# A change to a kernel

A Trainium2 kernel in raw Bass. Each change is traced through the code before it is run; then its result is given, and at the end why.

## The inputs

The reference program's inputs, by name, type and shape:

~~~text
L0_attn_X: float32 [1, 1024, 256]
L0_attn_Wq: float32 [256, 256]
L0_attn_Wk: float32 [256, 64]
L0_attn_Wv: float32 [256, 64]
L0_attn_Wo: float32 [256, 256]
L0_ffn_gate_weight: float32 [16, 256]
L0_ffn_expert_bias: float32 [16]
L0_ffn_gate_proj: float32 [16, 128, 256]
L0_ffn_up_proj: float32 [16, 128, 256]
L0_ffn_down_proj: float32 [16, 256, 128]
L0_ffn_shared_gate: float32 [128, 256]
L0_ffn_shared_up: float32 [128, 256]
L0_ffn_shared_down: float32 [256, 128]
L0_c: float32 [1, 256]
L0_wmod: float32 [256, 1536]
L1_attn_Wq: bfloat16 [4, 256, 256]
L1_attn_bq: bfloat16 [4, 256]
L1_attn_Wk: bfloat16 [4, 256, 256]
L1_attn_bk: bfloat16 [4, 256]
L1_attn_Wv: bfloat16 [4, 256, 256]
L1_attn_bv: bfloat16 [4, 256]
L1_attn_Wo: bfloat16 [4, 256, 256]
L1_attn_bo: bfloat16 [4, 256]
L1_ffn_gate_w: float32 [64, 256]
L1_ffn_gate_bias: float32 [64]
L1_ffn_w1: float32 [64, 64, 256]
L1_ffn_w2: float32 [64, 256, 64]
L1_ffn_shared_up: float32 [256, 256]
L1_ffn_shared_down: float32 [256, 256]
L1_c: float32 [1, 256]
L1_wmod: float32 [256, 1536]
~~~

## The kernel

This version passes the check below. Parts that the changes do not touch are left out, as marked.

~~~python
import concourse.bass as bass
from concourse import mybir
from concourse.alu_op_type import AluOpType as ALU
from contextlib import ExitStack
import numpy as np
F32 = mybir.dt.float32
F32R = mybir.dt.float32r
BF16 = mybir.dt.bfloat16
ACT = mybir.ActivationFunctionType
AX = mybir.AxisListType
P = 128
T = 1024
D = 256
NJ = T // P
NC = D // P
HALF = 512
NH = T // HALF
BANKS = 8
EPS = 1e-5
HEADS, KV_HEADS, DH = 32, 8, 8
GQ = HEADS // KV_HEADS
# ... lines 22 to 24 left out
BIG = 3.0e38
E0, G0, TOPG0, K0, SCALE0 = 16, 4, 2, 4, 2.5
E1, G1, TOPG1, K1, SCALE1 = 64, 8, 4, 6, 2.5
LAYERS = 4
class Order:
    def __init__(self, eng, sem):
        self.eng, self.sem, self.done, self.peak = eng, sem, 0, 0
    def mark(self, ins):
        ins.then_inc(self.sem, 1)
        self.done = self.done + 1
        return ins
    def settle(self):
        self.eng.wait_ge(self.sem, self.done)
    def link(self, ins):
        self.mark(ins)
        self.settle()
class Chip:
    def __init__(self, nc, ctx):
        self.nc, self.ctx = nc, ctx
        self.ps = ctx.enter_context(nc.psum_tensor("ps", [P, BANKS, HALF], F32))
        self.xT = self.sb("xT", [P, NC, T])
        self.h_hi = self.sb("h_hi", [P, NC, T], F32R)
        self.h_lo = self.sb("h_lo", [P, NC, T], F32R)
        self.ident = self.sb("ident", [P, P])
        self.mods = [self.sb(f"mod{i}", [P, 12]) for i in range(2)]
        self.norm_sems = [self.sem("ln_" + s) for s in ("tok", "var", "sd", "rstd", "xna", "xnd", "back", "hi", "hf", "ord")]
        self.norms = 0
        self.warm, self.warmed = self.sb("warm", [P, 16]), 0
    def sb(self, name, shape, dt=F32, ctx=None):
        return (ctx or self.ctx).enter_context(self.nc.sbuf_tensor(name, shape, dt))
    def sem(self, name):
        return self.ctx.enter_context(self.nc.semaphore(name))
    def keep_busy(self, bank, n):
        for _ in range(n):
            self.nc.tensor.matmul(self.ps[:, bank, :], self.ident[:], self.xT[:, 0, 0:HALF], start=True, stop=True)
# ... lines 60 to 64 left out
class Modulation:
    loaded = False
    def __init__(self, nc, chip, ctx, layer, c_cols, wmod):
        n = f"mo{layer}_"
        self.nc, self.chip, self.mod, self.c_cols, self.wmod = nc, chip, chip.mods[layer], c_cols, wmod
        self.w = chip.sb(n + "w", [P, NC, 6 * D], ctx=ctx)
# ... lines 71 to 78 stand in the diff
    def split(self, pool):
        pass
    def activate(self, act):
        act.wait_ge(self.c_done, 16)
        self.nc.scalar.activation(self.c_act[:], self.c_in[:], ACT.Silu).then_inc(self.act_done, 1)
    def products(self, pe, bank):
        pe.wait_ge(self.act_done, 1)
        pe.wait_ge(self.w_in, 16)
        for m in range(6 * NC):
            for k in range(NC):
# ... lines 89 to 99 stand in the diff
        order.mark(nc.vector.tensor_scalar(scales, scales, 1.0, None, ALU.add))
        order.mark(nc.vector.tensor_scalar(sign, gates, 0.0, None, ALU.is_ge))
        order.link(nc.vector.tensor_scalar(minus, gates, -1.0, None, ALU.mult))
# ... lines 103 to 105 left out
        nc.vector.tensor_tensor(gates, sign, size, ALU.mult).then_inc(self.ready, 1)
        dve.wait_ge(self.ready, 1)
def first_load(nc, chip, x, ident, others):
    with ExitStack() as ctx:
        xt = chip.sb("x_tok", [P, NJ, D], ctx=ctx)
        x_in = [chip.sem(f"fl_x{i}") for i in range(NH)]
        id_in, turned = (chip.sem("fl_" + s) for s in ("id", "turned"))
# ... lines 113 to 115 left out
        def _(sp):
            sp.dma_start(chip.ident[:], ident).then_inc(id_in, 16)
# ... lines 118 to 139 left out
def norm(nc, chip, tag, layer, shift, scale, beside, mod=None):
    n = f"ln{tag}_"
    with ExitStack() as ctx:
        xn = chip.sb(n + "xn", [P, NJ, D], ctx=ctx)
        hf = chip.sb(n + "hf", [P, NH * NC, HALF], ctx=ctx)
# ... lines 145 to 149 left out
        tok_ready, var_ready, sd_ready, rstd_ready, xn_act, xn_dve, back_ready, hi_ready, hf_ready, order_sem = chip.norm_sems
# ... lines 151 to 187 left out
        def _(dve):
# ... lines 189 to 198 left out
            nc.vector.tensor_scalar(var[:], mv[:, :, 1], EPS, None, ALU.add).then_inc(var_ready, 1)
# ... lines 200 to 206 left out
                .then_inc(rstd_ready, 1)
            for j in (2, 3, 6, 7):
                nc.vector.tensor_scalar(xn[:, j, :], chip.ps[:, j // 2, (j % 2) * D:(j % 2 + 1) * D],
# ... lines 210 to 216 stand in the diff
                if i % 2 == 0:
                    dve.wait_ge(back_ready, 2 * k + half + 1)
                    nc.vector.tensor_scalar(hf[:, i + 1, :], chip.ps[:, 4 + i + 1, :],
                                            mod_col(chip, layer, scale, 1), mod_col(chip, layer, shift, 1),
                                            ALU.mult, ALU.add).then_inc(hf_ready, 1)
# ... lines 222 to 251 left out
def three_parts(pe_out, nc, w_hi, w_lo, m_hi, m_lo, chunks, last_inc=None):
# ... lines 253 to 261 left out
    def __init__(self, nc, chip, ctx, wq, wk, wv, rep_q, rep_k, lanes):
        self.nc = nc
        self.sources = (wq, 0, D), (wk, D, D + 64), (wv, D + 64, D + 128)
        self.constants = rep_q, rep_k, lanes
        self.raw = chip.sb("ap_w", [P, NC, D + 2 * 64], ctx=ctx)
        self.wd = [chip.sb(f"ap_wd{i}", [P, NC, 5, 2, 64], F32R, ctx) for i in range(2)]
        self.wv = [chip.sb(f"ap_wv{i}", [P, NC, 64], F32R, ctx) for i in range(2)]
        self.rk = chip.sb("ap_rk", [P, KV_HEADS, P], ctx=ctx)
        self.rk_r = chip.sb("ap_rk_r", [P, KV_HEADS, P], F32R, ctx)
        self.rq = chip.sb("ap_rq", [P, 2, P], ctx=ctx)
        self.lane = chip.sb("ap_lane", [P, 2], ctx=ctx)
        self.w_in, self.c_in, self.w_split, self.r_ready, self.order_sem = (
            chip.sem("ap_" + s) for s in ("w", "c", "split", "r", "sord"))
    def load(self, sp):
        rep_q, rep_k, lanes = self.constants
# ... lines 277 to 282 left out
        nc, order = self.nc, Order(pool, self.order_sem)
        pool.wait_ge(self.w_in, 48)
        wide = [self.raw[:, k, 0:5 * 64].rearrange("p (t n) -> p t n", t=5).unsqueeze(2).to_broadcast([P, 5, 2, 64])
                for k in range(NC)]
# ... lines 287 to 304 left out
    def __init__(self, nc, chip, ctx, weights_ctx, wq, wk, wv, wo, rep_q, rep_k, lanes):
        self.nc, self.chip, self.wo = nc, chip, wo
        self.qT = chip.sb("a_qT", [P, 5, T], F32R, ctx)
        self.krep = chip.sb("a_krep", [P, KV_HEADS, T], F32R, ctx)
        self.vall = chip.sb("a_vall", [P, KV_HEADS, NJ, QUAD], ctx=ctx)
        self.repq_r = chip.sb("a_repq_r", [P, 2, P], F32R, ctx)
        self.id_r = chip.sb("a_id_r", [P, P], F32R, ctx)
        self.out = chip.sb("a_out", [P, NJ, D], ctx=ctx)
        self.kk = [chip.sb(f"a_kk{i}", [P, GQ, T], F32R, ctx) for i in range(2)]
        self.wo_raw = chip.sb("a_wo", [P, NC, D], ctx=ctx)
        self.wo_in, self.zeroed, self.kk_done = (chip.sem("a_" + s) for s in ("wo_in", "zeroed", "kk_done"))
        self.weights = Attention0Weights(nc, chip, weights_ctx, wq, wk, wv, rep_q, rep_k, lanes)
# ... lines 317 to 328 left out
        mm, hi_done, freed, rep_mm, v_mm, rep_a, rep_d, zeroed = (
            chip.sem("ap_" + s) for s in ("mm", "hi", "free", "rmm", "vmm", "ra", "rd", "z"))
# ... lines 331 to 396 left out
    ps = chip.ps
    UNITS, STEPS = KV_HEADS * NH, NJ
    LEAD = 10
    SLOTS, LAG = 4, 2
# ... lines 401 to 412 left out
        m4 = chip.sb("ac_m4", [P, 2, 4, P], F32R, ctx)
        rinv = chip.sb("ac_ri", [P, 2, 4, GQ], ctx=ctx)
        (score_full, score_free, max_full, max_free, m_ready, pv_mm, o_out, zeroed, order_sem) = (
            chip.sem("ac_" + s) for s in ("sful", "sfre", "mful", "mfre", "mrdy", "pv", "out", "zero", "ord"))
# ... lines 417 to 523 left out
            def turn(u):
                pe.wait_ge(o_out, u + 1)
                bank = m_bank(("turn", u))
                for q in range(4):
                    last = nc.tensor.transpose(ps[:, bank, q * P:(q + 1) * P], ot[:, u % 2, q * P:(q + 1) * P],
                                               chip.ident[:])
                last.then_inc(max_full, 1)
# ... lines 531 to 643 left out
def attention0_output(nc, chip, att):
    with ExitStack() as ctx:
        w_raw, out = att.wo_raw, att.out
        w_hi = chip.sb("ao_wh", [P, NC, D], F32R, ctx)
        w_lo = chip.sb("ao_wl", [P, NC, D], F32R, ctx)
        w_split, turned, hi_done, lo_done, mm, order_sem = (
            chip.sem("ao_" + s) for s in ("ws", "turned", "hi", "lo", "mm", "ord"))
        block = ctx.enter_context(nc.Block())
        @block.vector
        def _(dve):
# ... lines 654 to 657 left out
            for i in range(NH * NC):
                half, c = i // NC, i % NC
                cols = slice(half * HALF, (half + 1) * HALF)
# ... lines 661 to 663 left out
            for i in range(NH * NC):
                half, c = i // NC, i % NC
                cols = slice(half * HALF, (half + 1) * HALF)
# ... lines 667 to 677 left out
        def _(pe):
# ... lines 679 to 684 left out
            pe.wait_ge(w_split, 1)
            for i in range(NH * NC):
                half, c = i // NC, i % NC
                cols = slice(half * HALF, (half + 1) * HALF)
                pe.wait_ge(lo_done, (half + 1) * NC)
                three_parts(chip.ps[:, 4 + i, :], nc,
                            lambda k: w_hi[:, k, c * P:(c + 1) * P], lambda k: w_lo[:, k, c * P:(c + 1) * P],
                            lambda k: chip.h_hi[:, k, cols], lambda k: chip.h_lo[:, k, cols],
                            range(NC)).then_inc(mm, 1)
class Router:
    loaded = False
    BANK = 6
    def __init__(self, nc, chip, ctx, tag, gate_w, gate_b, tri, n_experts, n_groups, top_groups, top_k, scaling):
        self.nc, self.chip, self.sources, E, G = nc, chip, (gate_w, gate_b, tri), n_experts, n_groups
        self.E, self.G, self.top_groups, self.top_k, self.scaling = E, G, top_groups, top_k, scaling
        ES, JG = E // G, NJ * G
        n = f"r{tag}_"
# ... lines 702 to 715 stand in the diff
            chip.sem(n + s) for s in ("w", "b", "ws", "so", "lg", "sg", "st", "kp", "cwr", "tu", "rdy", "ord"))
    def load(self, sp):
        gate_w, gate_b, tri = self.sources
        E, G = self.E, self.G
        sp.dma_start(self.raw[:], gate_w.rearrange("(k p) n -> p k n", p=P)).then_inc(self.w_in, 16)
        sp.dma_start(self.bias[:], gate_b.rearrange("(a e) -> a e", a=1).to_broadcast([P, E])).then_inc(self.b_in, 16)
        sp.dma_start(self.tri[:], tri[:, 0:G, 0:G]).then_inc(self.b_in, 16)
    def split(self, pool):
        order = Order(pool, self.split_order)
        pool.wait_ge(self.w_in, 16)
        order.link(self.nc.gpsimd.tensor_copy(self.hi[:], self.raw[:]))
        self.nc.gpsimd.tensor_tensor(self.lo[:], self.raw[:], self.hi[:].bitcast(F32), ALU.subtract)\
            .then_inc(self.w_split, 1)
    def logits(self, pe):
        chip, E = self.chip, self.E
        pe.wait_ge(self.w_split, 1)
        for half in range(NH):
            cols = slice(half * HALF, (half + 1) * HALF)
# ... lines 734 to 737 left out
    def turn_scores(self, pe):
        for j in range(NJ):
            if j % 4 == 0:
                pe.wait_ge(self.sig_done, j // 4 + 1)
            last = self.nc.tensor.transpose(self.chip.ps[:, self.BANK, j * self.E:(j + 1) * self.E],
                                            self.scoreT[:, j * P:(j + 1) * P], self.chip.ident[0:self.E, 0:self.E])
        last.then_inc(self.score_turned, 1)
# ... lines 745 to 752 stand in the diff
        for half in range(NH):
            act.wait_ge(self.logit_mm, half + 1)
# ... lines 755 to 757 left out
    def choose(self, dve, between):
        nc, E, G, top, top_groups, top_k, scaling = (self.nc, self.E, self.G, self.top, self.top_groups,
                                                     self.top_k, self.scaling)
        ES, JG = E // G, NJ * G
        score, biased, bias, tri_t, gsum, gmask, gfill, cmp_a, cmp_b, masked, replaced, best, wsum, winv, cw = (
            self.score, self.biased, self.bias, self.tri, self.gsum, self.gmask, self.gfill, self.cmp_a, self.cmp_b,
# ... lines 764 to 770 stand in the diff
        order.link(tt(biased[:], turned, bias[:].unsqueeze(1).to_broadcast([P, NJ, E]), ALU.add))
        nc.vector.tensor_copy(score[:], turned).then_inc(self.kept, 1)
# ... lines 773 to 785 left out
        other = gsum[:].unsqueeze(2).to_broadcast([P, NJ, G, G])
# ... lines 787 to 790 left out
        between()
        order.link(tt(cmp_a[:], cmp_a[:], cmp_b[:], ALU.max))
# ... lines 793 to 803 stand in the diff
        order.settle()
        between()
# ... lines 806 to 811 left out
        dve.wait_ge(self.kept, 1)
        order.link(tt(masked[:], masked[:], score[:], ALU.mult))
        order.link(nc.vector.tensor_reduce(wsum[:], masked[:], AX.X, ALU.add))
        order.link(ts(wsum[:], wsum[:], 1e-20, None, ALU.add))
# ... lines 816 to 1060 stand in the diff
                    cols = slice(half * HALF, (half + 1) * HALF)
                    nc.vector.scalar_tensor_tensor(chip.xT[:, c, cols], chip.ps[:, c * NH + half, :],
                                                   mod_col(chip, layer, 5, c), chip.xT[:, c, cols], ALU.mult, ALU.add)
class Attention1Weights:
    loaded = False
    SCALE = float(D) ** -0.5
    def __init__(self, nc, chip, ctx, matrices, biases):
        self.nc, self.matrices, self.biases = nc, matrices, biases
        self.raw = chip.sb("b_wraw", [P, 4, NC, D], BF16, ctx)
        self.b_raw = chip.sb("b_braw", [P, 4, LAYERS, NC], BF16, ctx)
        self.w = chip.sb("b_w", [P, 4, NC, D], F32R, ctx)
        self.w_in, self.wo_in, self.b_in, self.w_ready, self.order_sem = (
            chip.sem("b_" + s) for s in ("win", "woin", "bin", "wok", "sord"))
    def load_qkv(self, sp, i):
        for n in range(3):
            sp.dma_start(self.raw[:, n], self.matrices[n][i].rearrange("(k p) n -> p k n", p=P))\
                .then_inc(self.w_in, 16)
    def load_o(self, sp, i):
        sp.dma_start(self.raw[:, 3], self.matrices[3][i].rearrange("(k p) n -> p k n", p=P)).then_inc(self.wo_in, 16)
# ... lines 1080 to 1092 left out
def attention1(nc, chip, weights):
    ps = chip.ps
# ... lines 1095 to 1099 left out
    SLOTS = 3
# ... lines 1101 to 1117 left out
        w_in, wo_in, b_in, w_ready = weights.w_in, weights.wo_in, weights.b_in, weights.w_ready
# ... lines 1119 to 1176 left out
                def turn(j):
                    pe.wait_ge(s_norm, i * NJ + (j + 1))
                    if j == 0:
                        pe.wait_ge(v_los, i * VB + VB)
                    else:
                        pe.wait_ge(t_lo, i * NJ + j)
                    for kt in range(NJ):
                        last = nc.tensor.transpose(ps[:, T_BANK + kt // 4, (kt % 4) * P:(kt % 4 + 1) * P],
                                                   pr[:, j % SLOTS, kt * P:(kt + 1) * P], chip.ident[:])
                    last.then_inc(t_mm, 1)
# ... lines 1187 to 1245 left out
            def keep(blocks, i):
                for n, m, c, half, bank in blocks:
                    act.wait_ge(pj_mm, i * PJ + (n + 1))
                    nc.scalar.activation(qk_hi[:, m, c, halfcols(half)], ps[:, bank, :], ACT.Identity,
                                         bias=b[:, m, c:c + 1]).then_inc(pj_hi, 1)
# ... lines 1251 to 1321 left out
            def low(dst, psum, bias, hi, sem):
                nc.vector.scalar_tensor_tensor(dst, psum, bias, hi.bitcast(F32), ALU.add, ALU.subtract)\
                    .then_inc(sem, 1)
            def keep(blocks, i):
                for n, m, c, half, bank in blocks:
                    dve.wait_ge(pj_hi, i * PJ + (n + 1))
                    low(qk_lo[:, m, c, halfcols(half)], ps[:, bank, :], b[:, m, c:c + 1],
                        qk_hi[:, m, c, halfcols(half)], pj_lo)
# ... lines 1330 to 1428 left out
def store(nc, chip, out):
    with ExitStack() as ctx:
        o = chip.sb("s_o", [P, NJ, D], ctx=ctx)
        turned, kept, stored = (chip.sem("s_" + s) for s in ("turned", "kept", "stored"))
        block = ctx.enter_context(nc.Block())
        dst = out.rearrange("a (j p) d -> p (a j) d", p=P)
# ... lines 1435 to 1443 left out
        def _(dve):
            for b in range(NJ // 2):
                dve.wait_ge(turned, b + 1)
                nc.vector.tensor_copy(o[:, 2 * b:2 * b + 2, :],
                                      chip.ps[:, b, :].rearrange("p (j d) -> p j d", j=2)).then_inc(kept, 1)
        @block.sync
        def _(sp):
            for b in range(2):
                sp.wait_ge(kept, 2 * b + 2)
                sp.dma_start(dst[:, 4 * b:4 * b + 4, :], o[:, 4 * b:4 * b + 4, :]).then_inc(stored, 16)
# ... lines 1454 to 1460 stand in the diff
            with ExitStack() as start:
                att = Attention0(nc, chip, stage, start, wq0, wk0, wv0, wo0, rep_q, rep_k, lanes)
                mod = Modulation(nc, chip, start, 0, c0, wmod0)
                first_load(nc, chip, x, ident, (mod, att))
                norm(nc, chip, "0a", 0, 0, 1, (att,), mod)
                attention0_project(nc, chip, att)
            attention0_core(nc, chip, att)
# ... lines 1468 to 1474 stand in the diff
        with ExitStack() as stage:
            weights = Attention1Weights(nc, chip, stage, (wq1, wk1, wv1, wo1), (bq1, bk1, bv1, bo1))
            norm(nc, chip, "1a", 1, 0, 1, (weights,))
# ... lines 1478 to 1484 stand in the diff
def shape_constants():
    c = {"ident": np.eye(P, dtype=np.float32)}
    rep_q = np.zeros((P, 2, P), np.float32)
    rep_k = np.zeros((P, KV_HEADS, P), np.float32)
# ... lines 1489 to 1495 left out
                    rep_k[64 * k_lo + g * DH + d, g, col] = 1
    lanes = np.zeros((P, 2), np.float32)
# ... lines 1498 to 1506 stand in the diff
        return a.transpose(0, 2, 1).reshape(len(a), NC, P, P).transpose(0, 2, 1, 3).reshape(len(a), P, NC * P)
    last = np.concatenate([s_down[None], down]).transpose(0, 2, 1)
    return np.ascontiguousarray(np.concatenate([first(gate, s_gate), first(up, s_up), last], axis=2))
def squared_weights(w1, w2, s_up, s_down):
    i = w1.shape[1]
    up = np.concatenate([s_up.reshape(-1, i, D), w1]).reshape(-1, P, D)
    up = up.transpose(0, 2, 1).reshape(len(up), NC, P, P).transpose(0, 2, 1, 3).reshape(len(up), P, NC * P)
    down = np.concatenate([s_down.T.reshape(-1, i, D), w2.transpose(0, 2, 1)]).reshape(-1, P, D)
    return np.ascontiguousarray(np.concatenate([up, down], axis=2))
def kernel(**inputs):
# ... lines 1517 to 1519 left out
    cols = lambda v: v.reshape(NC, P).T
# ... lines 1521 to 1542 left out
~~~

## The check

Each version is built for the chip and then run in the instruction-level simulator with its race detector on. The run must end, and the outputs must be finite and agree with the reference within bounds. A version can fail by a data race, a semaphore race, a deadlock, NaN or inf, wrong values, a read of memory that it has not written, or a refusal by the build. The simulator fills memory that was never written with NaN and refuses most reads of bytes that still belong to an earlier tile. The race detector takes semaphore waits and drains, with what follows from them, as order. Queue order serves between TensorE's matmuls and transposes, except in the row-tile case below; on another engine it does not order a compute instruction's write after an earlier compute instruction's read, whatever the distance. It also counts as data races, when nothing orders them, two engines on one PSUM bank and 32-partition quadrant, reads included; two matmuls from different row tiles of one tiling mode into one bank and quadrant; and two Pool instructions in which different Q7 cores both read or both write the same 16 partitions, the cores being counted from each operand's start partition. A wait on an engine's compute instruction covers its earlier compute instructions. Most reads of SBUF or PSUM bytes last written under another tensor's name are refused, padding included.

## Change 1, to the kernel above

~~~diff
--- before.py
+++ after.py
@@ -71,8 +71,9 @@
         self.c_in = chip.sb(n + "c", [P, NC], ctx=ctx)
         self.c_act = chip.sb(n + "ca", [P, NC], ctx=ctx)
         self.tmp = chip.sb(n + "t", [P, 3, 2, NC], ctx=ctx)
-        self.w_in, self.c_done, self.act_done, self.mm_done, self.ready, self.order_sem = (
-            chip.sem(n + s) for s in ("w_in", "c_in", "act", "mm", "ready", "ord"))
+        self.raw = chip.sb(n + "raw", [P, 6 * NC], ctx=ctx)
+        self.w_in, self.c_done, self.act_done, self.mm_done, self.kept, self.ready, self.order_sem = (
+            chip.sem(n + s) for s in ("w_in", "c_in", "act", "mm", "kept", "ready", "ord"))
     def load(self, sp):
         sp.dma_start(self.c_in[:], self.c_cols).then_inc(self.c_done, 16)
         sp.dma_start(self.w[:], self.wmod.rearrange("(k p) n -> p k n", p=P)).then_inc(self.w_in, 16)
@@ -89,11 +90,14 @@
                 last = self.nc.tensor.matmul(self.chip.ps[:, bank, m:m + 1], self.w[:, k, m * P:(m + 1) * P],
                                              self.c_act[:, k:k + 1], start=(k == 0), stop=(k == NC - 1))
         last.then_inc(self.mm_done, 1)
-    def columns(self, dve, bank):
+    def keep(self, act, bank):
+        act.wait_ge(self.mm_done, 1)
+        self.nc.scalar.activation(self.raw[:], self.chip.ps[:, bank, 0:6 * NC], ACT.Copy).then_inc(self.kept, 1)
+    def columns(self, dve, source, done):
         nc, tmp = self.nc, self.tmp
         order = Order(dve, self.order_sem)
-        dve.wait_ge(self.mm_done, 1)
-        order.link(nc.vector.tensor_copy(self.mod[:], self.chip.ps[:, bank, 0:6 * NC]))
+        dve.wait_ge(done, 1)
+        order.link(nc.vector.tensor_copy(self.mod[:], source))
         by_kind = self.mod[:].rearrange("p (w c) -> p w c", c=NC)
         scales, gates = by_kind[:, 1::3, :], by_kind[:, 2::3, :]
         sign, size, minus = (tmp[:, i] for i in range(3))
@@ -210,7 +214,7 @@
                                         mv[:, j, 0:1], rstd[:, j:j + 1], ALU.subtract, ALU.mult)\
                     .then_inc(xn_dve, 1)
             if mod:
-                mod.columns(dve, BANKS - 1)
+                mod.columns(dve, chip.ps[:, BANKS - 1, 0:6 * NC], mod.mm_done)
             for i in range(NH * NC):
                 half, c = i // NC, i % NC
                 cols = slice(half * HALF, (half + 1) * HALF)
@@ -702,14 +706,14 @@
         sb = lambda name, shape, dt=F32: chip.sb(n + name, shape, dt, ctx)
         self.raw, self.hi, self.lo = sb("w", [P, NC, E]), sb("wh", [P, NC, E], F32R), sb("wl", [P, NC, E], F32R)
         self.bias, self.tri = sb("b", [P, E]), sb("tri", [P, G, G])
-        self.cwT = sb("cwT", [P, T], F32R)
+        self.cwT = sb("cwT", [E, T])
         self.score, self.biased = sb("s", [P, NJ, E]), sb("sb", [P, NJ, E])
         self.top = [[sb(f"t{lv}{i}", [P, JG, ES >> (lv + 1)]) for i in range(4)] for lv in range(ES.bit_length() - 1)]
         self.gsum, self.gmask, self.gfill = sb("g", [P, NJ, G]), sb("gm", [P, NJ, G]), sb("gf", [P, NJ, G])
         self.cmp_a, self.cmp_b = sb("ca", [P, NJ, G, G]), sb("cb", [P, NJ, G, G])
         self.masked, self.replaced, self.best = sb("m", [P, NJ, E]), sb("rp", [P, NJ, E]), sb("v8", [P, NJ, 8])
         self.wsum, self.winv = sb("ws", [P, NJ]), sb("wi", [P, NJ])
-        self.cw = sb("cw", [P, NJ, P], F32R)
+        self.cw = sb("cw", [P, NJ, E])
         self.scoreT = sb("sT", [E, T])
         (self.w_in, self.b_in, self.w_split, self.split_order, self.logit_mm, self.sig_done, self.score_turned,
          self.kept, self.cw_ready, self.turned, self.ready, self.order_sem) = (
@@ -745,8 +749,8 @@
     def turn(self, pe):
         pe.wait_ge(self.cw_ready, 1)
         for j in range(NJ):
-            last = self.nc.tensor.transpose(self.chip.ps[:, self.BANK + j // 4, (j % 4) * P:(j % 4 + 1) * P],
-                                            self.cw[:, j, :].bitcast(F32), self.chip.ident[:])
+            last = self.nc.tensor.transpose(self.chip.ps[0:self.E, self.BANK + j // 4, (j % 4) * P:(j % 4 + 1) * P],
+                                            self.cw[:, j, :], self.chip.ident[:])
             if j % 4 == 3:
                 last.then_inc(self.turned, 1)
     def scores(self, act):
@@ -764,7 +768,6 @@
             self.masked, self.replaced, self.best, self.wsum, self.winv, self.cw)
         order = Order(dve, self.order_sem)
         tt, ts = nc.vector.tensor_tensor, nc.vector.tensor_scalar
-        order.mark(nc.vector.memset(cw[:].bitcast(mybir.dt.uint32), 0))
         dve.wait_ge(self.b_in, 32)
         dve.wait_ge(self.score_turned, 1)
         turned = self.chip.ps[:, self.BANK, 0:NJ * E].rearrange("p (j e) -> p j e", j=NJ)
@@ -793,11 +796,11 @@
         order.link(nc.vector.tensor_reduce(gmask[:], cmp_a[:], AX.X, ALU.add))
         order.link(ts(gmask[:], gmask[:], float(top_groups), None, ALU.is_lt))
         between()
-        order.link(ts(gfill[:], gmask[:], BIG, -BIG, ALU.mult, ALU.add))
+        order.link(ts(gfill[:], gmask[:], 2.0, -1.0, ALU.mult, ALU.add))
+        order.link(ts(gfill[:], gfill[:], BIG, None, ALU.mult))
         m4 = masked[:].rearrange("p j (g e) -> p (j g) e", g=G)
         wide = [P, JG, ES]
-        order.link(tt(m4, b, gmask[:].rearrange("p j g -> p (j g)").unsqueeze(2).to_broadcast(wide), ALU.mult))
-        order.link(tt(m4, m4, gfill[:].rearrange("p j g -> p (j g)").unsqueeze(2).to_broadcast(wide), ALU.add))
+        order.link(tt(m4, b, gfill[:].rearrange("p j g -> p (j g)").unsqueeze(2).to_broadcast(wide), ALU.min))
         between()
         for j in range(NJ):
             order.mark(nc.vector.max(best[:, j, :], masked[:, j, :]))
@@ -816,245 +819,280 @@
         order.link(nc.vector.reciprocal(winv[:], wsum[:]))
         order.link(ts(winv[:], winv[:], scaling, None, ALU.mult))
         between()
-        order.link(tt(masked[:], masked[:], winv[:].unsqueeze(2).to_broadcast([P, NJ, E]), ALU.mult))
-        order.link(nc.vector.tensor_copy(cw[:, :, 0:E], masked[:]))
-        order.link(tt(cw[:, :, 64:64 + E], masked[:], cw[:, :, 0:E].bitcast(F32), ALU.subtract))
-        nc.vector.tensor_copy(winv[:], wsum[:]).then_inc(self.cw_ready, 1)
+        tt(cw[:], masked[:], winv[:].unsqueeze(2).to_broadcast([P, NJ, E]), ALU.mult).then_inc(self.cw_ready, 1)
     def keep(self, dve):
         for half in range(NH):
             dve.wait_ge(self.turned, half + 1)
             self.nc.vector.tensor_copy(self.cwT[:, half * HALF:(half + 1) * HALF],
-                                       self.chip.ps[:, self.BANK + half, :]).then_inc(self.ready, 1)
+                                       self.chip.ps[0:self.E, self.BANK + half, :]).then_inc(self.ready, 1)
 class Experts:
     loaded = False
-    SLOTS = 3
-    def __init__(self, nc, chip, ctx, tag, source, gated, n_plain, e2):
-        self.nc, self.source, self.gated, self.n_plain, self.e2 = nc, source, gated, n_plain, e2
+    RAWS, CWS = 2, 4
+    def __init__(self, nc, chip, ctx, tag, source, gated, n_plain, n_experts, slots, lag, looped, early):
+        self.nc, self.source, self.gated, self.n_plain, self.n_experts = nc, source, gated, n_plain, n_experts
         self.n_units = source.shape[0]
+        self.slots, self.lag, self.early = slots, lag, early
+        self.ahead = n_plain + lag
+        self.static = self.n_units - looped * slots
+        self.loops = looped
         self.ups = 2 if gated else 1
         self.wup = self.ups * NC * P
         wall = self.wup + D
         n = f"e{tag}_"
-        self.raw = [chip.sb(f"{n}raw{i}", [P, wall], ctx=ctx) for i in range(self.SLOTS)]
-        self.w_hi = [chip.sb(f"{n}wh{i}", [P, wall], F32R, ctx) for i in range(self.SLOTS)]
-        self.w_lo = [chip.sb(f"{n}wl{i}", [P, wall], F32R, ctx) for i in range(self.SLOTS)]
-        self.pick = [chip.sb(f"{n}pk{i}", [P, P], F32R, ctx) for i in range(self.SLOTS)]
-        self.e2_t = chip.sb(n + "e2", [P, 64], ctx=ctx)
+        self.raw = [chip.sb(f"{n}raw{i}", [P, wall], ctx=ctx) for i in range(self.RAWS)]
+        self.w_hi = [chip.sb(f"{n}wh{i}", [P, wall], F32R, ctx) for i in range(slots)]
+        self.w_lo = [chip.sb(f"{n}wl{i}", [P, wall], F32R, ctx) for i in range(slots)]
         self.zero = chip.sb(n + "zero", [P, 1], ctx=ctx)
-        self.w_in = [chip.sem(f"{n}win{i}") for i in range(self.SLOTS)]
-        self.e2_in, self.w_split, self.down_mm, self.order_sem = (chip.sem(n + s) for s in ("e2", "ws", "dm", "po"))
-        self.loops = (self.n_units - self.SLOTS) // self.SLOTS
-    def first_units(self, body):
-        for e in range(self.SLOTS):
-            body(e, e, 0, e < self.n_plain)
-    def later_units(self, eng, body):
+        self.w_in = [chip.sem(f"{n}win{i}") for i in range(self.RAWS)]
+        self.w_split, self.down_mm, self.order_sem = (chip.sem(n + s) for s in ("ws", "dm", "po"))
+    def place(self, i, pos, ring, back=0):
+        return (pos - back) % ring, i * (self.slots // ring) + (pos - back) // ring
+    def looped_units(self, eng, body):
         with eng.Fori(0, self.loops) as i:
-            for u in range(self.SLOTS):
-                body(i * self.SLOTS + (self.SLOTS + u), u, i + 1, False)
-        for e in range(self.SLOTS * (self.loops + 1), self.n_units):
-            body(e, e % self.SLOTS, e // self.SLOTS, False)
-    def units(self, eng, body):
-        self.first_units(body)
-        self.later_units(eng, body)
-    def load_unit(self, sp, e, slot, before):
-        if not (isinstance(before, int) and before == 0):
-            sp.wait_ge(self.w_split, e - (self.SLOTS - 1))
+            for u in range(self.slots):
+                body(i * self.slots + (self.static + u), i, self.static + u)
+    def load_unit(self, sp, e, i, pos):
+        slot, _ = self.place(i, pos, self.RAWS)
+        if pos >= self.RAWS:
+            sp.wait_ge(self.w_split, e - (self.RAWS - 1))
         sp.dma_start(self.raw[slot][:], self.source[e]).then_inc(self.w_in[slot], 16)
-    def split_unit(self, pool, order, e, slot, before, plain):
-        nc, n_plain = self.nc, self.n_plain
-        raw, w_hi, w_lo, pick = self.raw[slot], self.w_hi[slot], self.w_lo[slot], self.pick[slot]
-        order.done = e + 1 if plain else e * 2 + (1 - n_plain) if n_plain <= 1 else e * 2 - (n_plain - 1)
-        if not (isinstance(before, int) and before == 0):
-            pool.wait_ge(self.down_mm, e * 2 - (2 * self.SLOTS - 2))
-        pool.wait_ge(self.w_in[slot], before * 16 + 16)
-        def keep(dst, src, zeros):
-            order.link(nc.gpsimd.tensor_tensor(dst, src, zeros, ALU.add))
-        keep(w_hi[:], raw[:], self.zero[:].to_broadcast(list(raw.shape)))
-        if self.gated and not plain:
-            keep(pick[:], self.e2_t[:, bass.ds(e - n_plain, 1)].to_broadcast([P, P]), self.zero[:].to_broadcast([P, P]))
-        elif not plain:
-            keep(pick[:].rearrange("p (a b) -> p a b", a=2),
-                 self.e2_t[:, bass.ds(e * 2 - 2 * n_plain, 2)].unsqueeze(2).to_broadcast([P, 2, 64]),
-                 self.zero[:].unsqueeze(2).to_broadcast([P, 2, 64]))
+    def split_unit(self, pool, order, e, i, pos):
+        nc = self.nc
+        raw_slot, round_ = self.place(i, pos, self.RAWS)
+        slot, _ = self.place(i, pos, self.slots)
+        raw, w_hi, w_lo = self.raw[raw_slot], self.w_hi[slot], self.w_lo[slot]
+        order.done = e + 1
+        if pos >= self.slots:
+            pool.wait_ge(self.down_mm, e * 2 - (2 * self.slots - 2))
+        pool.wait_ge(self.w_in[raw_slot], round_ * 16 + 16)
+        order.link(nc.gpsimd.tensor_tensor(w_hi[:], raw[:], self.zero[:].to_broadcast(list(raw.shape)), ALU.add))
         nc.gpsimd.tensor_tensor(w_lo[:], raw[:], w_hi[:].bitcast(F32), ALU.subtract).then_inc(self.w_split, 1)
-        pool.wait_ge(self.w_split, e + 1)
     def load(self, sp):
-        sp.dma_start(self.e2_t[:], self.e2).then_inc(self.e2_in, 16)
-        self.first_units(lambda e, slot, before, plain: self.load_unit(sp, e, slot, before))
+        for e in range(self.early + self.RAWS):
+            self.load_unit(sp, e, 0, e)
     def split(self, pool):
         order = Order(pool, self.order_sem)
         order.link(self.nc.gpsimd.memset(self.zero[:], 0.0))
-        pool.wait_ge(self.e2_in, 16)
-        for e in range(self.n_plain):
-            self.split_unit(pool, order, e, e, 0, True)
+        for e in range(self.early):
+            self.split_unit(pool, order, e, 0, e)
 def experts(nc, chip, tag, exp, layer, router, mod=None):
-    NP, cwT = exp.n_plain, router.cwT
-    gated, n_units, UPS, WUP, WSLOTS, units = exp.gated, exp.n_units, exp.ups, exp.wup, exp.SLOTS, exp.units
-    w_hi, w_lo, pick, w_split, down_mm = exp.w_hi, exp.w_lo, exp.pick, exp.w_split, exp.down_mm
+    NP, LAG, S, PRE, STATIC, CWS = exp.n_plain, exp.lag, exp.slots, exp.ahead, exp.static, exp.CWS
+    gated, n_units, UPS, WUP = exp.gated, exp.n_units, exp.ups, exp.wup
+    w_hi, w_lo, w_split, down_mm, E = exp.w_hi, exp.w_lo, exp.w_split, exp.down_mm, exp.n_experts
+    RINGS = 4
     n = f"e{tag}_"
     with ExitStack() as ctx:
         a = chip.sb(n + "a", [P, 2, HALF], ctx=ctx)
-        t = chip.sb(n + "t", [P, 2, HALF], ctx=ctx)
-        hf = chip.sb(n + "hf", [P, 2, HALF], ctx=ctx)
-        hh = chip.sb(n + "hh", [P, 2, HALF], F32R, ctx)
-        hl = chip.sb(n + "hl", [P, 2, HALF], F32R, ctx)
-        first_mm, up_mm, pick_mm, a_done, t_done, hf_done, hh_done, hl_done = (
-            chip.sem(n + s) for s in ("fm", "um", "bm", "a", "t", "hf", "hh", "hl"))
+        t = chip.sb(n + "t", [P, S, 2, HALF], ctx=ctx)
+        cwb = chip.sb(n + "cwb", [P, CWS, 2, HALF], ctx=ctx)
+        hf = chip.sb(n + "hf", [P, RINGS, HALF], ctx=ctx)
+        hh = chip.sb(n + "hh", [P, RINGS, HALF], F32R, ctx)
+        hl = chip.sb(n + "hl", [P, RINGS, HALF], F32R, ctx)
+        cw_dram = nc.dram_tensor(n + "cwd", (E, T), F32).ap()
+        first_mm, up_mm, a_done, t_done, hf_done, hh_done, hl_done, cw_out = (
+            chip.sem(n + s) for s in ("fm", "um", "a", "t", "hf", "hh", "hl", "cwo"))
+        cw_in = [chip.sem(f"{n}cwi{i}") for i in range(CWS)]
         block = ctx.enter_context(nc.Block())
-        def first(e):
-            return isinstance(e, int) and e == 0
+        def load_weights(sp, c, i, pos):
+            slot, _ = exp.place(i, pos, CWS, NP)
+            if pos - NP >= CWS:
+                sp.wait_ge(hf_done, c * 2 - (2 * (NP + CWS) - 2))
+            if gated:
+                sp.dma_start(cwb[:, slot].rearrange("p h n -> p (h n)"), cw_dram[c - NP].unsqueeze(0).to_broadcast([P, T]))\
+                    .then_inc(cw_in[slot], 32)
+            else:
+                for k in range(2):
+                    sp.dma_start(cwb[k * 64:(k + 1) * 64, slot].rearrange("p h n -> p (h n)"),
+                                 cw_dram[c * 2 + (k - 2 * NP)].unsqueeze(0).to_broadcast([64, T])).then_inc(cw_in[slot], 16)
         @block.sync
         def _(sp):
-            exp.later_units(sp, lambda e, slot, before, plain: exp.load_unit(sp, e, slot, before))
+            for e in range(exp.early + exp.RAWS, PRE + 1):
+                exp.load_unit(sp, e, 0, e)
+            for half in range(NH):
+                cols = slice(half * HALF, (half + 1) * HALF)
+                sp.wait_ge(router.ready, half + 1)
+                sp.dma_start(cw_dram[:, cols], router.cwT[:, cols]).then_inc(cw_out, 16)
+            sp.wait_ge(cw_out, 16 * NH)
+            for e in range(PRE - 1, STATIC):
+                load_weights(sp, e - (LAG - 1), 0, e - (LAG - 1))
+                if e + 2 < STATIC:
+                    exp.load_unit(sp, e + 2, 0, e + 2)
+            def body(e, i, pos):
+                exp.load_unit(sp, e, i, pos)
+                load_weights(sp, e - (LAG - 1), i, pos - (LAG - 1))
+            exp.looped_units(sp, body)
+            for c in range(n_units - (LAG - 1), n_units):
+                load_weights(sp, c, 0, c)
+        def hl_of(eng, op, v, pos, source):
+            eng.wait_ge(hh_done, v + 1)
+            if pos >= RINGS:
+                eng.wait_ge(down_mm, v - (RINGS - 1))
+            op(hl[:, pos % RINGS, :], source, hh[:, pos % RINGS, :].bitcast(F32), ALU.subtract).then_inc(hl_done, 1)
         @block.gpsimd
         def _(pool):
             order = Order(pool, exp.order_sem)
-            exp.split_unit(pool, order, NP, NP, 0, False)
-            for u in range(2 * NP):
-                pool.wait_ge(hh_done, u + 1)
-                if u >= 2:
-                    pool.wait_ge(down_mm, u - 1)
-                nc.gpsimd.tensor_tensor(hl[:, u % 2, :], hf[:, u % 2, :], hh[:, u % 2, :].bitcast(F32), ALU.subtract)\
-                    .then_inc(hl_done, 1)
-            for e in range(NP + 1, WSLOTS):
-                exp.split_unit(pool, order, e, e, 0, False)
-            exp.later_units(pool, lambda e, slot, before, plain:
-                            exp.split_unit(pool, order, e, slot, before, plain))
-        def up_bank(half):
-            return 5 if gated else 4 + half
-        def pick_bank(half):
-            return 6 if gated else 6 + half
+            left = list(range(exp.early, PRE))
+            for e in range(NP):
+                for half in range(2):
+                    hl_of(pool, nc.gpsimd.tensor_tensor, 2 * e + half, 2 * e + half, t[:, e, half, :])
+                if left:
+                    k = left.pop(0)
+                    exp.split_unit(pool, order, k, 0, k)
+            for k in left + list(range(PRE, STATIC)):
+                exp.split_unit(pool, order, k, 0, k)
+            exp.looped_units(pool, lambda e, i, pos: exp.split_unit(pool, order, e, i, pos))
         @block.tensor
         def _(pe):
-            def up(e, par, half, plain):
+            def up(e, pos, half):
                 cols = slice(half * HALF, (half + 1) * HALF)
-                u = e * 2 + half
-                now = not first(e)
+                u, slot = e * 2 + half, pos % S
+                if half == 0:
+                    pe.wait_ge(w_split, e + 1)
                 for m in range(UPS):
-                    bank = 4 if gated and m == 0 else up_bank(half)
+                    bank = 4 + (m if gated else half)
                     if gated:
-                        if now or half:
+                        if pos or half:
                             pe.wait_ge(a_done if m == 0 else t_done, u)
-                    elif now:
+                    elif pos:
                         pe.wait_ge(a_done, u - 1)
                     three_parts(chip.ps[:, bank, :], nc,
-                                lambda k: w_hi[par][:, (m * NC + k) * P:(m * NC + k + 1) * P],
-                                lambda k: w_lo[par][:, (m * NC + k) * P:(m * NC + k + 1) * P],
+                                lambda k: w_hi[slot][:, (m * NC + k) * P:(m * NC + k + 1) * P],
+                                lambda k: w_lo[slot][:, (m * NC + k) * P:(m * NC + k + 1) * P],
                                 lambda k: chip.h_hi[:, k, cols], lambda k: chip.h_lo[:, k, cols],
                                 range(NC)).then_inc(first_mm if m == 0 else up_mm, 1)
-                if isinstance(e, int) and e == NP and half == 0:
-                    if mod:
-                        pe.wait_ge(router.kept, 1)
-                        mod.products(pe, router.BANK)
-                        pe.wait_ge(mod.ready, 1)
-                    else:
-                        chip.keep_busy(router.BANK + 1, 7)
-                    router.turn(pe)
-                if not plain:
-                    if isinstance(e, int) and e == NP:
-                        pe.wait_ge(router.ready, NH)
-                    if gated:
-                        pe.wait_ge(hf_done, u)
-                    elif not (isinstance(e, int) and e == NP):
-                        pe.wait_ge(t_done, u - (1 + 2 * NP))
-                    nc.tensor.matmul(chip.ps[:, pick_bank(half), :], pick[par][:], cwT[:, cols],
-                                     start=True, stop=True).then_inc(pick_mm, 1)
-            def down(e, par, half, last):
+            def down(d, pos, half, last=False):
+                slot, ring, v = pos % S, (2 * pos + half) % RINGS, d * 2 + half
                 def product(c, w, h, opens, closes):
-                    return nc.tensor.matmul(chip.ps[:, c * NH + half, :], w[par][:, WUP + c * P:WUP + (c + 1) * P],
-                                            h[:, half, :], start=opens, stop=closes, skip_group_check=True)
-                pe.wait_ge(hh_done, e * 2 + (half + 1))
+                    return nc.tensor.matmul(chip.ps[:, c * NH + half, :], w[slot][:, WUP + c * P:WUP + (c + 1) * P],
+                                            h[:, ring, :], start=opens, stop=closes, skip_group_check=True)
+                pe.wait_ge(hh_done, v + 1)
                 for c in range(NC):
-                    product(c, w_hi, hh, first(e), False)
+                    product(c, w_hi, hh, pos == 0, False)
                     product(c, w_lo, hh, False, False)
-                pe.wait_ge(hl_done, e * 2 + (half + 1))
+                pe.wait_ge(hl_done, v + 1)
                 for c in range(NC):
                     mm = product(c, w_hi, hl, False, last)
                 mm.then_inc(down_mm, 1)
-            def body(e, par, before, plain):
-                pe.wait_ge(w_split, e + 1)
+            def body(e, i, pos):
                 for half in range(2):
-                    up(e, par, half, plain)
-                    if not first(e):
-                        down(e - 1, (par - 1) % WSLOTS, half, False)
+                    up(e, pos, half)
+                    if pos - LAG >= NP:
+                        down(e - LAG, pos - LAG, half)
             router.logits(pe)
             router.turn_scores(pe)
-            units(pe, body)
-            for half in range(2):
-                down(n_units - 1, (n_units - 1) % WSLOTS, half, True)
+            for e in range(STATIC):
+                body(e, 0, e)
+                if 1 <= e <= NP:
+                    for half in range(2):
+                        down(e - 1, e - 1, half)
+                if e == NP and mod:
+                    mod.products(pe, router.BANK + 1)
+                if e == PRE - 1:
+                    if mod:
+                        pe.wait_ge(mod.kept, 1)
+                    router.turn(pe)
+            exp.looped_units(pe, body)
+            for d in range(n_units - LAG, n_units):
+                for half in range(2):
+                    down(d, d, half, d == n_units - 1)
         @block.scalar
         def _(act):
-            def body(e, par, before, plain):
+            def act_up(e, pos):
                 for half in range(2):
                     u = e * 2 + half
-                    bank = 4 if gated else 4 + half
+                    bank = 4 + (0 if gated else half)
                     act.wait_ge(first_mm, u + 1)
-                    if not first(e):
-                        act.wait_ge(t_done if gated else hf_done, u - 1)
+                    if pos:
+                        act.wait_ge(t_done, u - 1)
                     nc.scalar.activation(a[:, half, :], chip.ps[:, bank, :], ACT.Silu if gated else ACT.Relu)\
                         .then_inc(a_done, 1)
-                    if plain:
-                        act.wait_ge(t_done if gated else a_done, u + 1)
-                        if not first(e):
-                            act.wait_ge(hl_done, u - 1)
-                        nc.scalar.activation(hf[:, half, :], (t if gated else a)[:, half, :],
-                                             ACT.Copy if gated else ACT.Square).then_inc(hf_done, 1)
-                    act.wait_ge(hf_done, u + 1)
-                    if not first(e):
-                        act.wait_ge(down_mm, u - 1)
-                    nc.scalar.activation(hh[:, half, :], hf[:, half, :], ACT.Copy).then_inc(hh_done, 1)
+                    if not gated:
+                        act.wait_ge(a_done, u + 1)
+                        if pos >= S:
+                            act.wait_ge(hl_done, u - (2 * S - 1))
+                        nc.scalar.activation(t[:, pos % S, half, :], a[:, half, :], ACT.Square).then_inc(t_done, 1)
+            def act_hh(d, pos):
+                for half in range(2):
+                    v, ring = d * 2 + half, (2 * pos + half) % RINGS
+                    if pos < NP:
+                        act.wait_ge(t_done, v + 1)
+                    else:
+                        act.wait_ge(hf_done, v - (2 * NP - 1))
+                    if 2 * pos + half >= RINGS:
+                        act.wait_ge(down_mm, v - (RINGS - 1))
+                    source = t[:, pos, half, :] if pos < NP else hf[:, ring, :]
+                    nc.scalar.activation(hh[:, ring, :], source, ACT.Copy).then_inc(hh_done, 1)
+            def body(e, i, pos):
+                act_up(e, pos)
+                if pos < NP:
+                    act_hh(e, pos)
+                if pos - (LAG - 1) >= NP:
+                    act_hh(e - (LAG - 1), pos - (LAG - 1))
             if mod:
                 mod.activate(act)
             chip.warm_up(ACT.Sigmoid)
             router.scores(act)
             if gated:
                 chip.warm_up(ACT.Silu)
-            units(act, body)
+            for e in range(STATIC):
+                body(e, 0, e)
+                if e == NP and mod:
+                    mod.keep(act, router.BANK + 1)
+            exp.looped_units(act, body)
+            for d in range(n_units - (LAG - 1), n_units):
+                act_hh(d, d)
         @block.vector
         def _(dve):
-            def times_up(u, half):
+            def times_up(e, pos, half):
+                u = e * 2 + half
                 dve.wait_ge(a_done, u + 1)
                 dve.wait_ge(up_mm, u + 1)
-                nc.vector.tensor_tensor(t[:, half, :], a[:, half, :], chip.ps[:, 5, :], ALU.mult).then_inc(t_done, 1)
-            def inner(e, half):
-                u = e * 2 + half
-                dve.wait_ge(hl_done, u - 1)
-                if gated:
-                    times_up(u, half)
-                    dve.wait_ge(t_done, u + 1)
-                    other, picked = t, chip.ps[:, 6, :]
-                    dve.wait_ge(pick_mm, u - (2 * NP - 1))
-                else:
-                    dve.wait_ge(a_done, u + 1)
-                    dve.wait_ge(pick_mm, u - (2 * NP - 1))
-                    nc.vector.tensor_tensor(t[:, half, :], a[:, half, :], chip.ps[:, 6 + half, :], ALU.mult)\
-                        .then_inc(t_done, 1)
-                    dve.wait_ge(t_done, u - (2 * NP - 1))
-                    other, picked = t, a[:, half, :]
-                nc.vector.tensor_tensor(hf[:, half, :], other[:, half, :], picked, ALU.mult).then_inc(hf_done, 1)
-            def low(e, half):
-                u = e * 2 + half
-                dve.wait_ge(hh_done, u + 1)
-                dve.wait_ge(down_mm, u - 1)
-                nc.vector.tensor_tensor(hl[:, half, :], hf[:, half, :], hh[:, half, :].bitcast(F32), ALU.subtract)\
-                    .then_inc(hl_done, 1)
-            def body(e, par, before, plain):
-                if not plain:
-                    for half in range(2):
-                        inner(e, half)
-                        low(e, half)
-            halves = iter(range(2 * NP if gated else 0))
+                if pos >= S:
+                    dve.wait_ge(hl_done, u - (2 * S - 1))
+                nc.vector.tensor_tensor(t[:, pos % S, half, :], a[:, half, :], chip.ps[:, 5, :], ALU.mult)\
+                    .then_inc(t_done, 1)
+            def times_cw(d, i, pos, half):
+                v, ring = d * 2 + half, (2 * pos + half) % RINGS
+                slot, round_ = exp.place(i, pos, CWS, NP)
+                if half == 0:
+                    dve.wait_ge(cw_in[slot], round_ * 32 + 32)
+                if not gated:
+                    dve.wait_ge(t_done, v + 1)
+                if 2 * pos + half >= RINGS:
+                    dve.wait_ge(hl_done, v - (RINGS - 1))
+                nc.vector.tensor_tensor(hf[:, ring, :], t[:, pos % S, half, :], cwb[:, slot, half, :], ALU.mult)\
+                    .then_inc(hf_done, 1)
+            def low(d, pos, half):
+                hl_of(dve, nc.vector.tensor_tensor, d * 2 + half, 2 * pos + half, hf[:, (2 * pos + half) % RINGS, :])
+            def body(e, i, pos, ups):
+                d, dpos = e - (LAG - 1), pos - (LAG - 1)
+                for half in range(2):
+                    times_cw(d, i, dpos, half)
+                    if gated and ups:
+                        times_up(e, pos, half)
+                for half in range(2):
+                    low(d, dpos, half)
+            halves = iter([divmod(u, 2) for u in range(2 * PRE if gated else 0)])
+            WITHIN = 2 * PRE - 2
             def between():
-                for u in halves:
-                    times_up(u, u)
-                    break
+                for e, half in halves:
+                    times_up(e, e, half)
+                    return e * 2 + half + 1 < WITHIN
+                return False
             router.choose(dve, between)
+            router.keep(dve)
+            while between():
+                pass
+            for e, half in halves:
+                times_up(e, e, half)
             if mod:
-                mod.columns(dve, router.BANK)
-            router.keep(dve)
-            dve.wait_ge(hf_done, 2 * NP)
+                mod.columns(dve, mod.raw[:], mod.kept)
             dve.wait_ge(hl_done, 2 * NP)
-            units(dve, body)
+            for e in range(PRE - 1, STATIC):
+                body(e, 0, e, e >= PRE)
+            exp.looped_units(dve, lambda e, i, pos: body(e, i, pos, True))
+            for e in range(n_units, n_units + LAG - 1):
+                body(e, 0, e, False)
             for half in range(NH):
                 dve.wait_ge(down_mm, 2 * n_units - 1 + half)
                 for c in range(NC):
@@ -1454,7 +1492,7 @@
             sp.wait_ge(stored, 32)
 def two_adaln_layers_kernel(nc: bass.Bass, x, c0, wmod0, wq0, wk0, wv0, wo0, router0, router_bias0, experts0,
                             c1, wmod1, wq1, bq1, wk1, bk1, wv1, bv1, wo1, bo1, router1, router_bias1, experts1,
-                            ident, rep_q, rep_k, lanes, e2, tri, out):
+                            ident, rep_q, rep_k, lanes, tri, out):
     with ExitStack() as ctx:
         chip = Chip(nc, ctx)
         with ExitStack() as stage:
@@ -1468,7 +1506,7 @@
             attention0_output(nc, chip, att)
         with ExitStack() as stage:
             router = Router(nc, chip, stage, "0", router0, router_bias0, tri, E0, G0, TOPG0, K0, SCALE0)
-            exp = Experts(nc, chip, stage, "0", experts0, True, experts0.shape[0] - E0, e2)
+            exp = Experts(nc, chip, stage, "0", experts0, True, experts0.shape[0] - E0, E0, 4, 2, 2, 2)
             mod = Modulation(nc, chip, stage, 1, c1, wmod1)
             norm(nc, chip, "0b", 0, 3, 4, (router, exp, mod))
             experts(nc, chip, "0", exp, 0, router, mod)
@@ -1478,7 +1516,7 @@
             attention1(nc, chip, weights)
         with ExitStack() as stage:
             router = Router(nc, chip, stage, "1", router1, router_bias1, tri, E1, G1, TOPG1, K1, SCALE1)
-            exp = Experts(nc, chip, stage, "1", experts1, False, experts1.shape[0] - E1 // 2, e2)
+            exp = Experts(nc, chip, stage, "1", experts1, False, experts1.shape[0] - E1 // 2, E1, 8, 5, 3, 4)
             norm(nc, chip, "1b", 1, 3, 4, (router, exp))
             experts(nc, chip, "1", exp, 1, router)
         store(nc, chip, out)
@@ -1498,9 +1536,8 @@
     lanes[64:, 0] = -1
     for h in range(GQ):
         lanes[[h * QUAD + M_HI, h * QUAD + M_LO], 1] = 1
-    e2 = (np.arange(P)[:, None] % 64 == np.arange(64)[None, :]).astype(np.float32)
     tri = np.broadcast_to(np.tril(np.ones((8, 8), np.float32), -1), (P, 8, 8)).copy()
-    return c | {"rep_q": rep_q, "rep_k": rep_k, "lanes": lanes, "e2": e2, "tri": tri}
+    return c | {"rep_q": rep_q, "rep_k": rep_k, "lanes": lanes, "tri": tri}
 def gated_weights(gate, up, down, s_gate, s_up, s_down):
     def first(a, s):
         a = np.concatenate([s[None], a])
~~~

### Trace

1. Hunks in order.
- Modulation: adds `raw` [P,12] and semaphore `kept`. `keep` copies PSUM to `raw` on ScalarE, and `columns` takes a source and a semaphore.
- norm: passes bank 7 and `mm_done`.
- Router: `cwT` becomes [E,T] and `cw` [P,NJ,E], both F32. The memset goes, the group mask becomes `min`, and `turn`/`keep` use partitions 0:E of banks 6 and 7.
- Experts: 2 raw slots, `slots` weight slots, rings of 4 for hf/hh/hl, `t` with S slots, `cwb` with 4 slots filled through DRAM `cwd`. The pick matmul is gone.
- Signature: `e2` is dropped; the constructors get (4,2,2,2) and (8,5,3,4).

2. Counts. Layer 0: `gated_weights` prepends one shared unit, so NP=1, n_units=17, static 17-8=9, PRE=3. Layer 1: n_units=32+NP, static 8+NP, PRE=NP+5. `place` adds `slots // ring` rounds per trip: 4/2, 4/4, 8/2, 8/4, all whole. Slots repeat correctly across trips, and 2*slots is a multiple of RINGS.

3. Space, layer 1: weights 32 KiB, raw 4, t 32, cwb 16, rings 24, a 4, chip about 25, router about 32. That is about 170 KiB, well below 208.

4. Do raw loads and splits block each other? `exp.load` in layer 0 loads 0..3. Loads 2 and 3 wait `w_split` >= 1 and 2, and Pool splits 0 and 1 there. The unit 2 split comes after `hl_of` for unit 0. sp then loads 4..8 by `e + 2` and 9.. in the loop. Load 9 waits for split 7, which needs `down_mm` >= 8, units 0..3; their cwb rows were issued before. In layer 1, load 6 waits for split 4, the first in `left`. No cycle.

5. Is the removed `pool.wait_ge(self.w_split, e + 1)` missed? w_hi is rewritten S units later after `down_mm` >= 2(e-S+1). That down follows PE's `w_split` wait, so Pool's own read is finished. `order.done = e + 1` agrees with one memset plus one link per unit.

6. Can layer 0 block at `router.turn`? PE needs up(2), half 1, m=1, hence `t_done` >= 5, before it turns cw. DVE must therefore run times_up 0..4 inside `choose`. The printed `between()` calls number five, giving u=0..4. An extra call in the left-out lines gives at most u=5, which also needs only `t_done` >= 5. ScalarE does `act_up(2)` before `act_hh(1)`, so a_done reaches 6 first. The count closes exactly.

7. Bank 7 for modulation. PE has already waited for both `sig_done` in `turn_scores`. Products write bank 7, ScalarE reads it after `mm_done`, and PE waits `mod.kept` before `turn`. Bank 6 is rewritten only after `cw_ready`, and DVE's reads of `turned` precede that increment. No two engines meet there.

8. Router values: gfill = (2*gmask-1)*BIG is -BIG or +BIG, and `min` yields b or -BIG, the same selection as before. Every written `cw` column is read; the transpose of [128,E] gives [E,128], fitting `ps[0:self.E, ...]`. The DRAM write of each half waits `router.ready`, and its reads wait `cw_out` >= 32. `cwd` is thus written before it is read.

9. cwb. Load c waits `hf_done` >= 2c-2(NP+4)+2; for c=5, NP=1 that is 2, both halves of unit 1. Layer 0 increments by 32 from one DMA. The Trainium skill's DMA page says the sequencer adds the excess for a larger multiple of 16, so the full 32 means landed. Layer 1 has two DMAs of 16 and waits for their total. Row index `c * 2 + (k - 2 * NP)` adds a negative constant to a register expression; nothing printed shows that refused.

10. Rings. `act_hh` waits `down_mm` >= v-3, so down v-4 is done. hf is rewritten after `hl_done` >= v-3, covering low v-4 and, through hh, the ScalarE read. `t` is rewritten after `hl_done` >= u-(2S-1), covering readers of unit e-S. The plain hl comes from Pool; DVE waits `hl_done` >= 2NP before its own.

11. Pipeline order, layer 0, e=9: PE runs up(9,0), down(7,0), up(9,1), down(7,1). hh(7), hl(7) come from body 8. `low(8)` half 1 needs `down_mm` >= 14, down(6,1), also body 8. Layer 1: down(e-5) needs hh from body e-1. At the tail `act_hh(16)` and DVE's e=17 supply the last downs. No cycle.

12. Does gated `times_cw` read `t` safely, with `t_done` waited only `if not gated`? In body e-1, t(e-1,0) precedes times_cw(e-2,1), whose hf leads to hh and to low(e-2,1)'s wait, so it is covered. t(e-1,1) is covered because times_up(e,0) waits `up_mm` and PE's up(e,0) waited `t_done` >= 2e. At e=3, times_cw(2,1) follows times_up(3,0) likewise.

13. At the tail, e=17 has ups False. times_cw(16,1) reads what times_up(16,1) wrote, and no wait reaches t_done 34: `hl_done` >= 30 and `hh_done` >= 32 both lead to earlier work. Three DVE instructions, low(15,0), low(15,1) and times_cw(16,0), stand between. The Trainium skill's VectorE page reports stale data between consecutive operations and says one intervening DVE operation removes it. The check names a write after an earlier read as unordered at any distance; this is a read after an earlier write. Values should be right, but whether the detector accepts the order remains open.

14. PSUM downs: `start` only at pos 0; unit 0 opens banks 0..3 and later units accumulate. The final reads wait `down_mm` 2n-1+half, with other banks for the other half.

15. Weighing: slots, thresholds, banks and values all close. The riskiest access is the read of t(16,1) in times_cw(16,1), closed only by the three operations between, not by a semaphore. A data race is the leading alternative; the builder's treatment of register expressions is next. The forecast is a narrow pass.

Verdict before the run: it passes the check (chance of passing: 60 in 100).

### Result

The version failed with a data race.

~~~text
RaceCondition: Single-core race (core 0)
READ(e0_t) without proper synchronization with prior op WRITE(e0_t) which is DVE instruction #669, but this READ is only synchronized with DVE instructions through #668.
Prior Instruction I-6619 : DVE TensorTensor wait:S[e0_hl]>=R[DVE_tmp_6616] out=[dt.float32@e0_t_set+512:[[4096, 128], [1, 512]]] in=[dt.float32@e0_a_set+512:[[1024, 128], [1, 512]], dt.float32@ps_set+2560:[[4096, 128], [1, 512]]] op=AluOpType.mult  update:S[e0_t]++1
Current Instruction I-6632 : DVE TensorTensor wait:S[e0_hl]>=30 out=[dt.float32@e0_hf_set+512:[[2048, 128], [1, 512]]] in=[dt.float32@e0_t_set+512:[[4096, 128], [1, 512]], dt.float32@e0_cwb_set+3584:[[4096, 128], [1, 512]]] op=AluOpType.mult  update:S[e0_hf]++1
~~~

## Trying a fix

Step 13 found this read: the prior instruction's `e0_t_set+512` output is t(16,1), DVE #669. The current instruction, `times_cw(16,1)`, waits only `hl_done` >= 30 and is ordered through #668. Its `t_done` wait stands under `if not gated:`, so it must become unconditional.

~~~diff
--- before.py
+++ after.py
@@ -1057,6 +1057,5 @@
                 if half == 0:
                     dve.wait_ge(cw_in[slot], round_ * 32 + 32)
-                if not gated:
-                    dve.wait_ge(t_done, v + 1)
+                dve.wait_ge(t_done, v + 1)
                 if 2 * pos + half >= RINGS:
                     dve.wait_ge(hl_done, v - (RINGS - 1))
~~~

For v=33 the wait becomes `t_done` >= 34, the increment of the very write named as prior. Every awaited increment comes from an earlier instruction in the DVE queue, including at e=2, so the wait cannot close a cycle. Layer 1 keeps its wait. No buffer or semaphore is added. The remaining risk is a fault in layer 1 that the first race hid, or one in unprinted lines; the printed rings close, so passing is likelier. Chance of passing: 82 in 100.

The patched version passed the check.

The run confirms that the unconditional `t_done` wait clears the race and leaves no other fault for the check; the patched version was not run on a chip. It is a real semaphore order, so it cures the fault. In full gated trips the wait only repeats order that other waits already gave. No part of the change is given up, and the printed code shows no other place to mend.

## Why change 1 failed

The check's own text decides the case: semaphore waits and drains, with what follows from them, count as order, and between compute instructions queue order serves only TensorE's matmuls and transposes, except in the row-tile case. Before the change, `inner` ran `dve.wait_ge(t_done, u + 1)` right after `times_up` in the gated case, so each read of `t` had its own wait.

On a chip, the Trainium skill's VectorE page gives stale same-engine reads between consecutive operations, removed by one intervening DVE operation. Three stand here, so likely only the checker objects; that is a measurement, not a guarantee.

The trace in hindsight. Step 13 found the exact pair and counted the waits correctly, then left it open: "whether the detector accepts the order remains open". It took the clause on a write after an earlier read as perhaps leaving a read after a write to queue order, which the check grants to TensorE alone. Its own finding that "no wait reaches t_done 34" was therefore already the failure.

Step 15 called the read "closed only by the three operations between, not by a semaphore" and still forecast a pass. It used a measurement of what a chip does to answer a question about the detector.

Step 12 holds for full trips. The tail call `body(e, 0, e, False)` removes the `times_up` that covered half 1. The thresholds in steps 4, 6, 10 and 11 hold on a recount, and the patched version passed with them unchanged.

To carry over. When a software pipeline relies on the next unit's work to order a same-engine DVE read after a DVE write, trace the drain trips where that work is switched off. If no chain of semaphore waits or drains reaches the write there, count it as a race under this check, however many DVE instructions stand between.
